# Conditioned transformer block with self-attention, top-k cross-attention, gated MLP and final attention

A Trainium2 kernel in raw Bass, and a series of changes to it. Each change is traced through the code, then its result is given.

The kernel handles 16 batch items in 4 iterations of 4 slots, and each iteration runs 12 attention phases (SELF, CROSS, LAST for each slot) of 4 units, one unit being 4 heads. In each step PE scores one unit, transposes the weights of an earlier one and multiplies a still earlier one by the padded values and by columns of ones; the DVE finds row maxima or the top entries and divides by the sums, ScalarE computes the exponentials and copies transposes out of PSUM, and Pool masks the CROSS weights. The dense parts (normalisation, projections, gated MLP, skips) are placed at fixed steps by `PLAN` and `AHEAD`, the latter for work of the following iteration, and share two PSUM banks. All ordering between engines is by explicit semaphores, whose counts are computed from the iteration, the unit or phase number and the part numbers in `NTH` and `DENSE`.

## The inputs

The reference program's inputs, by name, type and shape:

~~~text
x: float32 [16, 128, 256]
cond_1024: float32 [16, 256]
ctx_1024: float32 [16, 128, 256]
L0_xcond_w_ada: float32 [256, 2304]
L0_xcond_b_ada: float32 [2304]
L0_xcond_w_qkv: float32 [256, 768]
L0_xcond_b_qkv: float32 [768]
L0_xcond_w_so: float32 [256, 256]
L0_xcond_b_so: float32 [256]
L0_xcond_w_q: float32 [256, 256]
L0_xcond_b_q: float32 [256]
L0_xcond_w_kv: float32 [256, 512]
L0_xcond_b_kv: float32 [512]
L0_xcond_w_co: float32 [256, 256]
L0_xcond_b_co: float32 [256]
L0_xcond_w_m1: float32 [256, 2048]
L0_xcond_b_m1: float32 [2048]
L0_xcond_w_m2: float32 [1024, 256]
L0_xcond_b_m2: float32 [256]
L1_xcond_Wq: float32 [256, 256]
L1_xcond_bq: float32 [256]
L1_xcond_Wkv: float32 [256, 512]
L1_xcond_bkv: float32 [512]
L1_xcond_Wp: float32 [256, 256]
L1_xcond_bp: float32 [256]
L1_xcond_Wss_q: float32 [256, 512]
L1_xcond_bss_q: float32 [512]
L1_xcond_Wss_kv: float32 [256, 512]
L1_xcond_bss_kv: float32 [512]
~~~

## The kernel

This version passes the check below. Parts that the changes do not touch are left out, as marked.

~~~python
from contextlib import ExitStack
import concourse.bass as bass
from concourse import mybir
F32 = mybir.dt.float32
ALU = mybir.AluOpType
ACT = mybir.ActivationFunctionType
AX = mybir.AxisListType
P = 128
B = 16
C = 256
CK = C // P
H = 16
D = C // H
HC = P // D
HID = 1024
HB = HID // P
SLOTS = 4
ITERS = B // SLOTS
QH = 4
PHASES = 3 * SLOTS
UNITS = PHASES * (H // QH)
RING = 6
FILLS = PHASES // RING
GONE = -(2.0 ** 127)
SELF, CROSS, LAST, MLP, CTX = range(5)
LNS = {SELF: 1e-6, CROSS: 1e-6, MLP: 1e-6, LAST: 1e-5, CTX: 1e-5}
NMOD = 4 * len(LNS)
NBIAS = 18 + 4 + 4 + 4 + 2 + 2 + 2 + 2 + 16
SCORE_AHEAD, TURN_LAG, SUM_LAG, O_LAG = 1, 3, 4, 5
SCORE_BANKS, TURN_BANKS, DENSE_BANKS = 3, 2, 2
EARLY, ON_TIME, LATE = range(3)
def dve_order(part):
    if part[0] in ("norm", "glu"):
        return EARLY
    return LATE if part[0] == "kv" or part[0] == "q" and part[1] != LAST else ON_TIME
PLAN, AHEAD = {}, {}
def _put(step, *part):
    if step < 0:
        AHEAD.setdefault(step + UNITS, []).append(part)
    else:
        PLAN.setdefault(step, []).append(part)
for _s in range(SLOTS):
    _first = 4 * _s
    for _step, *_part in (
            (-8, "stats", SELF), (-6, "norm", SELF), (-6, "turn", SELF), (-5, "kv", SELF), (-5, "q", SELF),
            (5, "skip", SELF), (8, "out", SELF), (8, "stats", CROSS), (9, "skip", CROSS), (10, "norm", CROSS),
            (10, "turn", CROSS), (12, "q", CROSS), (5, "stats", CTX),
            (7, "norm", CTX), (7, "turn_ctx", CTX), (9, "kv", CROSS), (18, "kv", LAST)):
        _put(_first + _step, *_part, _s)
    _first += 4 * SLOTS
    for _step, *_part in (
            (8, "out", CROSS), (8, "stats", MLP), (9, "norm", MLP), (9, "turn", MLP), (9, "skip", MLP),
            (10, "up", 0), (11, "glu", 0), (11, "up", 1), (12, "glu", 1), (12, "out", MLP),
            (12, "stats", LAST), (13, "norm", LAST), (13, "turn", LAST), (13, "skip", LAST),
            (14, "q", LAST), (24, "out", LAST)):
        _put(_first + _step, *_part, _s)
STEPS = range(-SCORE_AHEAD, max(max(PLAN), UNITS + O_LAG - 1) + 1)
DENSE_USES = {"q": 1, "kv": 1, "turn": 1, "turn_ctx": 1, "out": 1, "up": 2}
NTH, COUNT = {}, {}
for _plan in (AHEAD, PLAN):
    for _t in sorted(_plan):
        for _part in _plan[_t]:
            _sort = {"turn_ctx": "turn"}.get(_part[0], _part[0])
            NTH[_part] = COUNT.get(_sort, 0)
            COUNT[_sort] = NTH[_part] + 1
# ... lines 66 to 70 left out
DENSE, DENSE_FIRST, N_DENSE, N_FIRST = {}, {}, 0, 0
# ... lines 72 to 85 left out
GATE = {SELF: 0, CROSS: 1, MLP: 2}
N_OUT = COUNT["out"]
WEIGHTS = {("out", SELF): ("so",), ("kv", CROSS): ("kv",), ("q", CROSS): ("q",), ("out", CROSS): ("co",),
           ("up", 0): ("m1",), ("out", MLP): ("m2",), ("kv", LAST): ("lkv",), ("q", LAST): ("lq",),
           ("out", LAST): ("lp",)}
SCALED = {("q", CROSS): 2, ("q", LAST): 3}
KV_ORDER = [part[1:] for part in sorted((q for q in NTH if q[0] == "kv"), key=NTH.get)]
QUERY_BIAS = {SELF: 26, CROSS: 30, LAST: 34}
KEY_BIAS = {SELF: 28, CROSS: 32, LAST: 36}
def block_kernel(nc, a, out):
    with ExitStack() as ctx:
        def sb(name, *shape):
            return ctx.enter_context(nc.sbuf_tensor(name, list(shape), F32))
        def bank(name):
            return ctx.enter_context(nc.psum_tensor(name, [P, 512], F32))
        def sem(name):
            return ctx.enter_context(nc.semaphore(name))
# ... lines 103 to 134 left out
        ln_stats = sb("ln_stats", P, 4, 6)
        ln_mv = sb("ln_mv", P, 4, 2)
        ln_var = sb("ln_var", P, 4, 1)
        ln_rstd = sb("ln_rstd", P, 4, 1)
        h_t = sb("h_t", P, SLOTS, CK, P)
        ctx_t = sb("ctx_t", P, 1, CK, P)
        ctx_norm_t = sb("ctx_norm_t", P, 3, CK, P)
        q_t = sb("q_t", P, RING, CK, P)
        k_t = sb("k_t", P, 3, CK, P)
        k_blocks = sb("k_blocks", P, RING, CK, HC, P)
        v_pad = sb("v_pad", P, RING, H // 2, 2, 32)
        neg_max = sb("neg_max", P, 4, QH)
        probs = sb("probs", P, 4, QH, P)
        left = sb("left", P, 4, QH, P)
        top8 = sb("top8", P, 2, QH, 8)
        probs_t = sb("probs_t", P, 3, QH, P)
        inv_sum = sb("inv_sum", P, CK, P)
        o_t = sb("o_t", P, CK, P)
        lin_a = sb("lin_a", P, 2, 4, P)
        tanh_a = sb("tanh_a", P, 2, 4, P)
        half_b = sb("half_b", P, 2, 4, P)
        glu = sb("glu", P, HB, P)
        gate_rows = glu[0:B].rearrange("p j t -> p (j t)")[:, 0:3 * C]
        gates_dram = nc.dram_tensor("gates_dram", (B, 3 * C), F32).ap()
        FIRST = 2
        arena = k_blocks[:, FIRST:].rearrange("p r c h t -> p (r c h t)")
        NADA = 9 * C
# ... lines 162 to 213 left out
        tanh_done = sem("tanh_done")
        half_b_done = sem("half_b_done")
        silu_done = sem("silu_done")
        glu_done = sem("glu_done")
        dense_ready = sem("dense_ready")
        dense_free = [sem(f"dense_free{n}") for n in range(DENSE_BANKS)]
        scores_ready = sem("scores_ready")
        topk_step = sem("topk_step")
        scored = sem("scored")
        left_ready = sem("left_ready")
        probs_ready = sem("probs_ready")
        mask_done = sem("mask_done")
        top_ready = sem("top_ready")
        turned = sem("turned")
        probs_t_ready = sem("probs_t_ready")
        o_ready = sem("o_ready")
        inv_done = sem("inv_done")
        o_t_ready = sem("o_t_ready")
        block = ctx.enter_context(nc.Block())
        def phase_of(kind, s):
            return SLOTS * kind + s
        @block.sync
        def _(sp):
            def chunks(w):
                return w.rearrange("(c p) n -> p c n", p=P)
            def rows(v):
                return v.rearrange("(c p) -> c p", p=P)
            sp.dma_start(cond, a["cond_1024"]).then_inc(cond_loaded, 16)
            at = 0
# ... lines 243 to 263 left out
            def place_k(part, i):
                r = phase_of(*part[1:]) % RING
                sp.wait_ge(k_ready, i * COUNT["kv"] + NTH[part] + 1)
                for h in range(HC):
                    rows_h = slice(D * h, D * h + D)
                    sp.dma_start(k_blocks[rows_h, r, :, h, :], k_t[rows_h, NTH[part] % 3]).then_inc(k_placed[r], 16)
# ... lines 270 to 273 left out
            for key, dst, src in (("kv", w_kv, "L0_xcond_w_kv"), ("so", w_so, "L0_xcond_w_so"),
                                  ("q", w_q, "L0_xcond_w_q"), ("lq", l_q, "L1_xcond_Wq")):
                sp.dma_start(dst[:], chunks(a[src])).then_inc(w_loaded[key], 16)
            sp.wait_ge(blocks_zeroed, 1)
            for t in sorted(AHEAD):
# ... lines 279 to 284 left out
            for key, dst, src in (("lkv", l_kv, "L1_xcond_Wkv"),
                                  ("m1", w_m1, "L0_xcond_w_m1"), ("co", w_co, "L0_xcond_w_co"),
                                  ("m2", w_m2, "L0_xcond_w_m2"), ("lp", l_p, "L1_xcond_Wp")):
                sp.dma_start(dst[:], chunks(a[src])).then_inc(w_loaded[key], 16)
            sp.wait_ge(setup_dve, 9)
            sp.dma_start(gates_dram, gate_rows).then_inc(gates_stored, 16)
# ... lines 291 to 295 left out
            def body(i, more):
                for t in STEPS:
                    for part in PLAN.get(t, ()):
                        name, kind, s = part
                        nxt = (i + 1) * SLOTS + s
                        if name == "kv":
                            place_k(part, i)
                            if kind == CROSS and more:
                                sp.dma_start(ctx_in[:, s, :], a["ctx_1024"][nxt]).then_inc(ctx_loaded[s], 16)
                        if name == "out":
                            if kind == LAST or more:
                                sp.wait_ge(x_done, i * N_OUT + NTH[part] + 1)
                                sp.sem_inc(sp_passed, 1)
                            if kind == LAST:
                                sp.dma_start(out[i * SLOTS + s], x_mid[:, s, :]).then_inc(y_stored, 16)
                            if kind == SELF and more:
                                sp.dma_start(x_in[:, s, :], a["x"][nxt]).then_inc(x_loaded[s], 16)
                            if kind == MLP and more:
                                sp.dma_start(gates[:, s, :], gates_dram[nxt].partition_broadcast(P)).then_inc(gates_loaded[s], 16)
                    for part in AHEAD.get(t, ()) if more else ():
                        if part[0] == "kv":
                            place_k(part, i + 1)
                sp.wait_ge(y_stored, (i + 1) * 16 * SLOTS)
                sp.sem_inc(y_gone, 1)
# ... lines 320 to 323 left out
        def _(pool):
            nc.gpsimd.memset(ident[:], 0.0).then_inc(ident_step, 1)
            pool.wait_ge(ident_step, 1)
            nc.gpsimd.affine_select(out=ident[:], in_=ident[:], compare_op=ALU.not_equal, fill=1.0,
                                    base=0, pattern=[[-1, P]], channel_multiplier=1).then_inc(consts_ready, 1)
            nc.gpsimd.memset(minus_half[:], -0.5)
            nc.gpsimd.memset(v_pad[:], 0.0)
            nc.gpsimd.memset(one_cols[:], 0.0).then_inc(ident_step, 1)
            pool.wait_ge(ident_step, 2)
            nc.gpsimd.memset(one_cols[:, 0, 0:D], 1.0)
            nc.gpsimd.memset(one_cols[:, 1, D:2 * D], 1.0).then_inc(consts_ready, 1)
            nc.gpsimd.memset(k_blocks[:, 0:FIRST], 0.0).then_inc(blocks_zeroed, 1)
            def scale_query(kind):
                key, w = {SELF: "qkv", CROSS: "q", LAST: "lq"}[kind], w_query[kind]
                pool.wait_ge(w_loaded[key], 16)
                nc.gpsimd.tensor_scalar(w, w, 0.25, 1.0, ALU.mult, ALU.mult).then_inc(w_scaled, 1)
            pool.wait_ge(consts_ready, 2)
            scale_query(SELF)
            def dense_part(part, i, base, round_, n_dense):
                name, kind, s = part
                n = NTH[part]
                if name == "stats":
                    pool.wait_ge(stats_done, i * COUNT["stats"] + n + 1)
                    pool.sem_inc(pool_passed, 1)
                    nc.gpsimd.tensor_scalar(ln_var[:, n % 4], ln_mv[:, n % 4, 1:2], LNS[kind], 1.0,
                                            ALU.add, ALU.mult).then_inc(var_done, 1)
                    pool.wait_ge(var_done, i * COUNT["stats"] + n + 1)
                    nc.gpsimd.tensor_tensor(ln_rstd[:, n % 4], ln_var[:, n % 4], minus_half[:],
                                            ALU.pow).then_inc(rstd_done, 1)
                if name == "skip":
                    x_old = x_in if kind == SELF else x_mid
                    if kind == SELF:
                        pool.wait_ge(x_loaded[s], (i + 1) * 16)
                        pool.wait_ge(gates_loaded[s], (i + 1) * 16)
                    else:
                        before = {CROSS: SELF, MLP: CROSS, LAST: MLP}[kind]
                        pool.wait_ge(x_done, i * N_OUT + NTH["out", before, s] + 1)
                    bias = b_out[:, {SELF: 0, CROSS: 1, LAST: 2, MLP: 3}[kind], :]
                    if s == 0:
                        pool.wait_ge(b_out_loaded, 4 * 16)
                    if kind in GATE:
                        g = gates[:, s, GATE[kind] * C:(GATE[kind] + 1) * C]
                        nc.gpsimd.tensor_tensor(x_skip[:, s, :], bias, g, ALU.mult).then_inc(skip_part, 1)
                        m = n - sum(1 for q in PLAN_SKIPS_LAST if q < n)
                        pool.wait_ge(skip_part, i * (COUNT["skip"] - SLOTS) + m + 1)
                        bias = x_skip[:, s, :]
                    nc.gpsimd.tensor_tensor(x_skip[:, s, :], x_old[:, s, :], bias,
                                            ALU.add).then_inc(skip_ready, 1)
                if name == "glu":
                    pool.wait_ge(silu_done, i * COUNT["glu"] + n + 1)
                    pool.wait_ge(half_b_done, i * COUNT["glu"] + n + 1)
                    nc.gpsimd.tensor_tensor(glu[:, 4 * kind:4 * kind + 4], tanh_a[:, n % 2],
                                            half_b[:, n % 2], ALU.mult).then_inc(glu_done, 1)
            def dense_parts(i, t, more, early):
                for part in PLAN.get(t, ()):
                    if (part[0] in ("stats", "glu")) == early:
                        dense_part(part, i, i * N_DENSE, i * (N_DENSE // DENSE_BANKS),
                                   (DENSE if more else DENSE_LAST)[part])
                for part in AHEAD.get(t, ()) if more else ():
                    if (part[0] in ("stats", "glu")) == early:
                        dense_part(part, i + 1, i * N_DENSE, i * (N_DENSE // DENSE_BANKS), DENSE[part])
            def body(i, more):
                for t in STEPS:
                    dense_parts(i, t, more, True)
                    if 0 <= t < UNITS and SLOTS * 4 <= t < 2 * SLOTS * 4:
                        n = t - SLOTS * 4
                        pool.wait_ge(left_ready, i * 4 * SLOTS + n + 1)
                        pool.sem_inc(pool_passed, 1)
                        nc.gpsimd.tensor_scalar(left[:, t % 4], left[:, t % 4], GONE, None,
                                                ALU.is_equal).then_inc(mask_done, 1)
                        pool.wait_ge(mask_done, i * 4 * SLOTS + n + 1)
                        pool.wait_ge(probs_ready, i * UNITS + t + 1)
                        nc.gpsimd.tensor_tensor(left[:, t % 4], left[:, t % 4], probs[:, t % 4],
                                                ALU.mult).then_inc(top_ready, 1)
                    dense_parts(i, t, more, False)
            for t in sorted(AHEAD):
                for part in AHEAD[t]:
                    dense_part(part, 0, 0, 0, DENSE_FIRST[part])
            scale_query(CROSS)
            pool.wait_ge(setup_dve, 9)
            nc.gpsimd.memset(k_blocks[:, FIRST:FIRST + 2], 0.0).then_inc(blocks_zeroed, 1)
            scale_query(LAST)
            with pool.Fori(0, ITERS - 1) as i:
                body(i, True)
            body(ITERS - 1, False)
        @block.scalar
        def _(act):
            act.wait_ge(cond_loaded, 16)
            nc.scalar.activation(cond_tanh, cond, ACT.Tanh, scale=0.5).then_inc(setup_act, 1)
            def dense_part(part, i, base, round_, n_dense):
                name, kind, s = part
                n = n_dense
                if name in ("turn", "turn_ctx"):
# ... lines 417 to 432 left out
                    e.then_inc(h_ready, 1)
                    act.wait_ge(h_ready, i * 2 * COUNT["turn"] + 2 * NTH[part] + 2)
                    act.sem_inc(dense_free[n % DENSE_BANKS], 1)
                if name == "up":
# ... lines 437 to 448 left out
            def dense_parts(i, t, more):
                for part in PLAN.get(t, ()):
                    dense_part(part, i, i * N_DENSE, i * (N_DENSE // DENSE_BANKS),
                               (DENSE if more else DENSE_LAST)[part])
                for part in AHEAD.get(t, ()) if more else ():
                    dense_part(part, i + 1, i * N_DENSE, i * (N_DENSE // DENSE_BANKS), DENSE[part])
            def body(i, more):
                for t in STEPS:
                    u = t - TURN_LAG
                    if 0 <= u < UNITS:
                        act.wait_ge(turned, i * UNITS + u + 1)
                        nc.scalar.copy(probs_t[:, u % 3].rearrange("p h t -> p (h t)"),
                                       turn_bank[u % TURN_BANKS][:]).then_inc(probs_t_ready, 1)
                    if 0 <= t < UNITS:
                        act.wait_ge(scored, i * UNITS + t + 1)
                        for h in range(QH):
                            e = nc.scalar.activation(probs[:, t % 4, h], score_bank[t % SCORE_BANKS][:, P * h:P * h + P],
                                                     ACT.Exp, bias=neg_max[:, t % 4, h:h + 1])
                        e.then_inc(probs_ready, 1)
                    dense_parts(i, t, more)
            for t in sorted(AHEAD):
                for part in AHEAD[t]:
                    dense_part(part, 0, 0, 0, DENSE_FIRST[part])
            act.wait_ge(consts_ready, 2)
            act.wait_ge(setup_dve, 9)
            zero = one_cols[:, 0, D:D + 1]
            for r in range(FIRST + 2, RING):
                nc.scalar.copy(k_blocks[:, r].rearrange("p c h t -> p (c h t)"),
                               zero.broadcast_to([P, CK * HC * P])).then_inc(blocks_zeroed, 1)
            with act.Fori(0, ITERS - 1) as i:
                body(i, True)
            body(ITERS - 1, False)
        @block.vector
        def _(dve):
            dve.wait_ge(setup_act, 1)
            nc.vector.scalar_tensor_tensor(out=cond_silu, in0=cond_tanh, scalar=1.0, in1=cond,
                                           op0=ALU.add, op1=ALU.mult).then_inc(setup_dve, 1)
            dve.wait_ge(setup_dve, 1)
            nc.vector.tensor_scalar(cond_silu, cond_silu, 0.5, None, ALU.mult).then_inc(setup_dve, 1)
            dve.wait_ge(setup_pe, 1)
            nc.vector.tensor_copy(bias_cols[:], dense_bank[0][:, 0:NBIAS]).then_inc(setup_dve, 1)
# ... lines 490 to 501 left out
            nc.vector.tensor_scalar(bias_cols[:, 46:46 + HB], bias_cols[:, 46:46 + HB], 0.5, None,
                                    ALU.mult).then_inc(setup_dve, 1)
            dve.wait_ge(setup_pe, 2)
            nc.vector.tensor_copy(silu_t[:].rearrange("p c b -> p (c b)"),
# ... lines 506 to 541 left out
            def dense_part(part, i, base, round_, n_dense):
# ... lines 543 to 545 left out
                if name == "stats":
# ... lines 547 to 553 left out
                    else:
                        before = {CROSS: SELF, MLP: CROSS, LAST: MLP}[kind]
                        dve.wait_ge(x_done, i * N_OUT + NTH["out", before, s] + 1)
                    nc.vector.bn_stats(ln_stats[:, m % 4], src).then_inc(bn_done, 1)
                    dve.wait_ge(bn_done, i * COUNT["stats"] + m + 1)
                    dve.sem_inc(dve_passed, 1)
                    nc.vector.bn_aggr(ln_mv[:, m % 4], ln_stats[:, m % 4]).then_inc(stats_done, 1)
                if name == "norm":
                    src = {SELF: x_in, CTX: ctx_in}.get(kind, x_mid)[:, s, :]
                    dve.wait_ge(rstd_done, i * COUNT["stats"] + NTH["stats", kind, s] + 1)
                    g = NTH["stats", kind, s] % 4
                    nc.vector.tensor_scalar(x_norm[:, m % 3], src, ln_mv[:, g, 0:1], ln_rstd[:, g, 0:1],
                                            ALU.subtract, ALU.mult).then_inc(norm_done, 1)
                if name == "q":
                    r = phase_of(kind, s) % RING
                    b = bias_cols[:, QUERY_BIAS[kind]:QUERY_BIAS[kind] + CK]
                    dve.wait_ge(dense_ready, base + n + 1)
                    nc.vector.tensor_tensor(q_t[:, r], d[:, 0:C].rearrange("p (c t) -> p c t", t=P),
                                            b.unsqueeze(2).broadcast_to([P, CK, P]), ALU.add).then_inc(q_ready, 1)
                    dve.wait_ge(q_ready, i * COUNT["q"] + m + 1)
                    dve.sem_inc(dense_free[n % DENSE_BANKS], 1)
                if name == "kv":
# ... lines 576 to 581 left out
                    nc.vector.tensor_tensor(k_t[:, m % 3], d[:, 0:C].rearrange("p (c t) -> p c t", t=P),
                                            b.unsqueeze(2).broadcast_to([P, CK, P]), ALU.add).then_inc(k_ready, 1)
                    v = v_pad[:, r].rearrange("p g a j -> p (g a j)").rearrange("p (g w) -> p g w", w=64)
                    for odd in range(2):
# ... lines 586 to 588 left out
                    e.then_inc(v_ready, 1)
                    dve.wait_ge(v_ready, i * COUNT["kv"] + m + 1)
                    dve.sem_inc(dense_free[n % DENSE_BANKS], 1)
                if name == "out":
                    dve.wait_ge(dense_ready, base + n + 1)
                    skip = i * COUNT["skip"] + NTH["skip", kind, s] + 1
                    if kind == LAST:
                        dve.wait_ge(skip_ready, skip)
                        nc.vector.tensor_tensor(x_mid[:, s, :], d[:, 0:C], x_skip[:, s, :],
                                                ALU.add).then_inc(x_done, 1)
                        dve.wait_ge(x_done, i * N_OUT + m + 1)
                        dve.sem_inc(dense_free[n % DENSE_BANKS], 1)
                    else:
                        g = gates[:, s, GATE[kind] * C:(GATE[kind] + 1) * C]
                        dve.wait_ge(gates_loaded[s], (i + 1) * 16)
                        nc.vector.tensor_tensor(gated[:], d[:, 0:C], g, ALU.mult).then_inc(dense_free[n % DENSE_BANKS], 1)
                        dve.wait_ge(dense_free[n % DENSE_BANKS], round_ + n // DENSE_BANKS + 2)
                        dve.wait_ge(skip_ready, skip)
                        if kind == SELF:
                            dve.wait_ge(y_gone, i + 1)
                        nc.vector.tensor_tensor(x_mid[:, s, :], gated[:], x_skip[:, s, :],
                                                ALU.add).then_inc(x_done, 1)
                if name == "up":
                    dve.wait_ge(dense_ready, base + n + 1)
                    b = bias_cols[:, 38 + 4 * kind:42 + 4 * kind]
                    nc.vector.tensor_tensor(lin_a[:, m % 2], d[:].rearrange("p (j t) -> p j t", t=P),
                                            b.unsqueeze(2).broadcast_to([P, 4, P]), ALU.add).then_inc(lin_a_done, 1)
                    dve.wait_ge(lin_a_done, i * COUNT["up"] + m + 1)
                    dve.sem_inc(dense_free[n % DENSE_BANKS], 1)
                if name == "glu":
                    dve.wait_ge(tanh_done, i * COUNT["glu"] + m + 1)
                    nc.vector.scalar_tensor_tensor(
                        out=tanh_a[:, m % 2].rearrange("p j t -> p (j t)"),
                        in0=tanh_a[:, m % 2].rearrange("p j t -> p (j t)"), scalar=1.0,
                        in1=lin_a[:, m % 2].rearrange("p j t -> p (j t)"),
                        op0=ALU.add, op1=ALU.mult).then_inc(silu_done, 1)
            def dense_parts(i, t, more, when):
                for part in PLAN.get(t, ()):
                    if dve_order(part) == when:
                        dense_part(part, i, i * N_DENSE, i * (N_DENSE // DENSE_BANKS),
                                   (DENSE if more else DENSE_LAST)[part])
                for part in AHEAD.get(t, ()) if more else ():
                    if dve_order(part) == when:
                        dense_part(part, i + 1, i * N_DENSE, i * (N_DENSE // DENSE_BANKS), DENSE[part])
            def body(i, more):
                for t in STEPS:
                    dense_parts(i, t, more, EARLY)
                    u = t - O_LAG
                    if 0 <= u < UNITS and u % 4 == 3:
                        ph = u // 4
                        dve.wait_ge(o_ready, i * PHASES + ph + 1)
                        nc.vector.reciprocal(inv_sum[:], o_view[:, :, 1]).then_inc(inv_done, 1)
                        dve.wait_ge(inv_done, i * PHASES + ph + 1)
                        nc.vector.tensor_tensor(o_t[:], o_view[:, :, 0], inv_sum[:], ALU.mult).then_inc(o_t_ready, 1)
                    if 0 <= t < UNITS:
                        dve.wait_ge(scores_ready, i * UNITS + t + 1)
                        dve.sem_inc(dve_passed, 1)
                        if t // (4 * SLOTS) == CROSS:
                            top_k(i, t)
                        else:
                            nc.vector.tensor_reduce(neg_max[:, t % 4], score_bank[t % SCORE_BANKS][:].rearrange("p (h t) -> p h t", t=P),
                                                    AX.X, ALU.max, negate=True).then_inc(scored, 1)
                    dense_parts(i, t - 1, more, LATE)
                    dense_parts(i, t, more, ON_TIME)
            for t in sorted(AHEAD):
                for part in AHEAD[t]:
                    dense_part(part, 0, 0, 0, DENSE_FIRST[part])
            dve.wait_ge(setup_pe, 4)
            nc.vector.tensor_tensor(to_mod[:, 4:], mod_psum[:, 4:], mod_bias[:, 4:].unsqueeze(2).broadcast_to([P, NMOD - 4, B]),
                                    ALU.add).then_inc(setup_dve, 1)
            dve.wait_ge(gate_bias_loaded, 16)
            dve.wait_ge(setup_pe, 5)
            nc.vector.tensor_tensor(gate_rows[:, 0:2 * C], score_bank[1][0:B, :], gate_bias[:, 0:2 * C],
                                    ALU.add).then_inc(setup_dve, 1)
            nc.vector.tensor_tensor(gate_rows[:, 2 * C:3 * C], score_bank[2][0:B, 0:C], gate_bias[:, 2 * C:3 * C],
# ... lines 664 to 669 left out
        def _(pe):
            pe.wait_ge(consts_ready, 1)
            pe.wait_ge(rows_loaded, 9 * 16)
            nc.tensor.transpose(dense_bank[0][:, 0:NBIAS], bias_rows[:], ident[0:NBIAS, 0:NBIAS]).then_inc(setup_pe, 1)
            pe.wait_ge(setup_dve, 2)
            for c in range(CK):
# ... lines 676 to 678 left out
            def modulate(first, w):
                for j, block_w in enumerate(w, first):
                    for c in range(CK):
                        e = nc.tensor.matmul(score_bank[0][:, B * j:B * j + B], block_w[:, c], silu_t[:, c],
                                             start=(c == 0), stop=(c == CK - 1))
                return e
            def ada_blocks(k):
                return [w_ada[:, :, C * m + P * c:C * m + P * c + P] for m in (3 * k + 1, 3 * k) for c in range(CK)]
# ... lines 687 to 690 left out
            def dense_part(part, i, base, round_, n_dense):
# ... lines 692 to 701 left out
                if name == "turn":
                    pe.wait_ge(norm_done, i * COUNT["norm"] + NTH["norm", kind, s] + 1)
                    g = NTH["norm", kind, s] % 3
                    for c in range(CK):
                        e = nc.tensor.transpose(d[:, P * c:P * c + P], x_norm[:, g, P * c:P * c + P], ident[:])
                    e.then_inc(dense_ready, 1)
                if name == "turn_ctx":
                    pe.wait_ge(norm_done, i * COUNT["norm"] + NTH["norm", kind, s] + 1)
                    g = NTH["norm", kind, s] % 3
                    for c in range(CK):
# ... lines 712 to 715 left out
                if name == "q":
                    pe.wait_ge(h_ready, (i * COUNT["turn"] + NTH["turn", kind, s] + 1) * 2)
                    for j in range(CK):
                        for c in range(CK):
# ... lines 720 to 722 left out
                if name == "kv":
                    src = {SELF: h_t[:, s], CROSS: ctx_t[:, 0], LAST: ctx_norm_t[:, s % 3]}[kind]
                    turn = ("turn", SELF, s) if kind == SELF else ("turn_ctx", CTX, s)
                    pe.wait_ge(h_ready, (i * COUNT["turn"] + NTH[turn] + 1) * 2)
                    for j in range(CK):
                        for c in range(CK):
# ... lines 729 to 734 left out
                if name == "out" and kind != MLP:
                    pe.wait_ge(o_t_ready, i * PHASES + phase_of(kind, s) + 1)
                    for c in range(CK):
                        e = nc.tensor.matmul(d[:, 0:C], o_t[:, c], w_out[kind][:, c],
                                             start=(c == 0), stop=(c == CK - 1))
                    e.then_inc(dense_ready, 1)
                if name == "up":
                    if kind == 0:
                        pe.wait_ge(h_ready, (i * COUNT["turn"] + NTH["turn", MLP, s] + 1) * 2)
                    for lin in range(2):
                        d = dense_bank[(n + lin) % DENSE_BANKS]
# ... lines 746 to 753 left out
                if name == "out" and kind == MLP:
                    for j in range(HB):
                        if j % 4 == 0:
                            pe.wait_ge(glu_done, i * COUNT["glu"] + NTH["glu", j // 4, s] + 1)
                        e = nc.tensor.matmul(d[:, 0:C], glu[:, j], w_m2[:, j],
                                             start=(j == 0), stop=(j == HB - 1))
                    e.then_inc(dense_ready, 1)
            def dense_parts(i, t, more):
                for part in PLAN.get(t, ()):
                    dense_part(part, i, i * N_DENSE, i * (N_DENSE // DENSE_BANKS),
                               (DENSE if more else DENSE_LAST)[part])
                for part in AHEAD.get(t, ()) if more else ():
                    dense_part(part, i + 1, i * N_DENSE, i * (N_DENSE // DENSE_BANKS), DENSE[part])
            def body(i, more):
                for t in STEPS:
                    u = t - TURN_LAG
                    if 0 <= u < UNITS:
                        if u // (4 * SLOTS) == CROSS:
                            pe.wait_ge(top_ready, i * 4 * SLOTS + u - 4 * SLOTS + 1)
                            src = left
                        else:
                            pe.wait_ge(probs_ready, i * UNITS + u + 1)
                            src = probs
                        if u >= TURN_BANKS:
                            pe.wait_ge(probs_t_ready, i * UNITS + u - TURN_BANKS + 1)
                        for h in range(QH):
                            e = nc.tensor.transpose(turn_bank[u % TURN_BANKS][:, P * h:P * h + P], src[:, u % 4, h], ident[:])
                        e.then_inc(turned, 1)
                    u = t + SCORE_AHEAD
                    if 0 <= u < UNITS:
                        ph, c, blk = u // 4, u % 4 // 2, 4 * (u % 2)
                        kind, s, r = ph // SLOTS, ph % SLOTS, ph % RING
                        if u % 4 == 0:
                            pe.wait_ge(q_ready, i * COUNT["q"] + NTH["q", kind, s] + 1)
                            pe.wait_ge(k_placed[r], i * FILLS * 16 * HC + 16 * HC * (ph // RING + 1))
                        if u >= SCORE_BANKS:
                            pe.wait_ge(probs_ready, i * UNITS + u - SCORE_BANKS + 1)
                        nc.tensor.matmul(score_bank[u % SCORE_BANKS][:], q_t[:, r, c],
                                         k_blocks[:, r, c, blk:blk + 4].rearrange("p h t -> p (h t)"),
                                         start=True, stop=True).then_inc(scores_ready, 1)
                    u = t - SUM_LAG
                    if 0 <= u < UNITS:
                        ph, c = u // 4, u % 4 // 2
                        kind, s, r = ph // SLOTS, ph % SLOTS, ph % RING
                        if u % 4 == 0:
                            pe.wait_ge(v_ready, i * COUNT["kv"] + NTH["kv", kind, s] + 1)
                            if ph:
                                pe.wait_ge(o_t_ready, i * PHASES + ph)
                        pe.wait_ge(probs_t_ready, i * UNITS + u + 1)
                        for what in range(2):
                            for g in range(2):
                                lane = 32 * (2 * (u % 2) + g)
                                for odd in range(2):
                                    w = v_pad[:, r, 2 * (u % 4) + g, odd] if what == 0 else one_cols[:, odd]
                                    e = nc.tensor.matmul(o_view[lane:lane + 32, c, what], w, probs_t[:, u % 3, 2 * g + odd],
                                                         start=(odd == 0), stop=(odd == 1))
                        if u % 4 == 3:
                            e.then_inc(o_ready, 1)
                    dense_parts(i, t, more)
            for t in sorted(AHEAD):
                for part in AHEAD[t]:
                    if part == ("turn", SELF, 1):
                        for k in range(1, 3):
                            pe.wait_ge(ada_loaded[k], 16)
                            modulate(4 * k, ada_blocks(k))
                    dense_part(part, 0, 0, 0, DENSE_FIRST[part])
            pe.wait_ge(ss_loaded, 2 * 16)
            modulate(12, [w[:, :, P * c:P * c + P] for w in (ss_q, ss_kv) for c in range(4)]).then_inc(setup_pe, 1)
            for k in range(3):
                dst = score_bank[1][0:B, C * k:C * k + C] if k < 2 else score_bank[2][0:B, 0:C]
                for c in range(CK):
                    e = nc.tensor.matmul(dst, silu_t[:, c], w_ada[:, c, C * (3 * k + 2):C * (3 * k + 3)],
# ... lines 826 to 832 left out
PLAN_SKIPS_LAST = [NTH["skip", LAST, s] for s in range(SLOTS)]
_INS = ["x", "cond_1024", "ctx_1024", "L0_xcond_w_ada", "L0_xcond_b_ada", "L0_xcond_w_qkv", "L0_xcond_b_qkv",
# ... lines 835 to 838 left out
def kernel(**inputs):
# ... lines 840 to 845 left out
    for name in _INS:
        arr = np.ascontiguousarray(inputs[name])
        arrays[f"in_{name}"] = arr
        aps[name] = nc.dram_tensor(f"in_{name}", arr.shape, _mybir.dt.from_np(arr.dtype), kind="ExternalInput").ap()
    out = nc.dram_tensor("out_y", (B, P, C), F32, kind="ExternalOutput").ap()
# ... lines 851 to 854 left out
~~~

## The check

Each version is built for the chip and then run in the instruction-level simulator with its race detector on. The run must end, and the outputs must be finite and agree with the reference within bounds. A version can fail by a data race (a PSUM bank conflict among them), a semaphore race, a deadlock, NaN or inf, wrong values, a read of memory that it has not written, or a refusal by the build. The simulator fills memory that was never written with NaN and refuses most reads of bytes that still belong to an earlier tile.

## Change 1, to the kernel above

~~~diff
--- before.py
+++ after.py
@@ -637,9 +637,12 @@
                     if 0 <= u < UNITS and u % 4 == 3:
                         ph = u // 4
                         dve.wait_ge(o_ready, i * PHASES + ph + 1)
-                        nc.vector.reciprocal(inv_sum[:], o_view[:, :, 1]).then_inc(inv_done, 1)
-                        dve.wait_ge(inv_done, i * PHASES + ph + 1)
-                        nc.vector.tensor_tensor(o_t[:], o_view[:, :, 0], inv_sum[:], ALU.mult).then_inc(o_t_ready, 1)
+                        if ph // SLOTS == CROSS:
+                            nc.vector.reciprocal(inv_sum[:], o_view[:, :, 1]).then_inc(inv_done, 1)
+                            dve.wait_ge(inv_done, i * SLOTS + ph % SLOTS + 1)
+                            nc.vector.tensor_tensor(o_t[:], o_view[:, :, 0], inv_sum[:], ALU.mult).then_inc(o_t_ready, 1)
+                        else:
+                            nc.vector.tensor_copy(o_t[:], o_view[:, :, ph % 2]).then_inc(o_t_ready, 1)
                     if 0 <= t < UNITS:
                         dve.wait_ge(scores_ready, i * UNITS + t + 1)
                         dve.sem_inc(dve_passed, 1)
~~~

The change keeps the reciprocal and multiply for CROSS phases and, in SELF and LAST phases, copies `o_view[:, :, ph % 2]` straight into `o_t`. Two things are to be checked: whether `o_view[:, :, ph % 2]` holds the `v_pad` products in every phase that copies it, and whether the attention weights behind `o_t` are divided by their row sums in SELF and LAST phases.

PE is untouched: in each of the 12 phases `what` = 0 puts the `v_pad` products in slot 0 and `what` = 1 puts the `one_cols` products in slot 1. `ph % 2` is 0 in phases 0, 2, 8 and 10, and 1 in phases 1, 3, 9 and 11. In those last four, `o_t` receives row sums, which contain no value vector at all.

In the other four, slot 0 does hold the products. The weights come from `ACT.Exp` with bias `neg_max`; a row's largest entry is 1, so its 128 entries add up to between 1 and 128. The only division by that sum is the multiply by `inv_sum`, which now runs in CROSS phases alone. Phases 0, 2, 8 and 10 pass undivided products to the output projection.

Phase 0's undivided copy is met first, at step 8. The faults fall on different slots, even `s` and odd `s`, so neither hides the other. `o_t_ready` still rises once per phase and `inv_done` four times per iteration, as awaited, so the run ends with wrong outputs.

Verdict: it gives wrong values.

Result: the version gave wrong values.

~~~text
output 0 (16, 128, 256): relative error 9.014e-01 (under 2e-2 is asked for); farthest at (1, 1, 49): 82.49736785888672 for -28.29114532470703
~~~

## Change 2, to the kernel above

~~~diff
--- before.py
+++ after.py
@@ -144,6 +144,7 @@
         k_blocks = sb("k_blocks", P, RING, CK, HC, P)
         v_pad = sb("v_pad", P, RING, H // 2, 2, 32)
         neg_max = sb("neg_max", P, 4, QH)
+        row_sum = sb("row_sum", P, 4, QH)
         probs = sb("probs", P, 4, QH, P)
         left = sb("left", P, 4, QH, P)
         top8 = sb("top8", P, 2, QH, 8)
@@ -223,7 +224,8 @@
         left_ready = sem("left_ready")
         probs_ready = sem("probs_ready")
         mask_done = sem("mask_done")
-        top_ready = sem("top_ready")
+        inv_row_done = sem("inv_row_done")
+        weights_ready = sem("weights_ready")
         turned = sem("turned")
         probs_t_ready = sem("probs_t_ready")
         o_ready = sem("o_ready")
@@ -385,6 +387,13 @@
             def body(i, more):
                 for t in STEPS:
                     dense_parts(i, t, more, True)
+                    u = t - 1
+                    if 0 <= u < UNITS and u // (4 * SLOTS) != CROSS:
+                        n = u if u < 4 * SLOTS else u - 4 * SLOTS
+                        pool.wait_ge(inv_row_done, i * (UNITS - 4 * SLOTS) + n + 1)
+                        nc.gpsimd.tensor_tensor(probs[:, u % 4], probs[:, u % 4],
+                                                row_sum[:, u % 4].unsqueeze(2).broadcast_to([P, QH, P]),
+                                                ALU.mult).then_inc(weights_ready, 1)
                     if 0 <= t < UNITS and SLOTS * 4 <= t < 2 * SLOTS * 4:
                         n = t - SLOTS * 4
                         pool.wait_ge(left_ready, i * 4 * SLOTS + n + 1)
@@ -394,7 +403,7 @@
                         pool.wait_ge(mask_done, i * 4 * SLOTS + n + 1)
                         pool.wait_ge(probs_ready, i * UNITS + t + 1)
                         nc.gpsimd.tensor_tensor(left[:, t % 4], left[:, t % 4], probs[:, t % 4],
-                                                ALU.mult).then_inc(top_ready, 1)
+                                                ALU.mult).then_inc(weights_ready, 1)
                     dense_parts(i, t, more, False)
             for t in sorted(AHEAD):
                 for part in AHEAD[t]:
@@ -463,7 +472,8 @@
                         act.wait_ge(scored, i * UNITS + t + 1)
                         for h in range(QH):
                             e = nc.scalar.activation(probs[:, t % 4, h], score_bank[t % SCORE_BANKS][:, P * h:P * h + P],
-                                                     ACT.Exp, bias=neg_max[:, t % 4, h:h + 1])
+                                                     ACT.Exp, bias=neg_max[:, t % 4, h:h + 1],
+                                                     accum_out=row_sum[:, t % 4, h:h + 1])
                         e.then_inc(probs_ready, 1)
                     dense_parts(i, t, more)
             for t in sorted(AHEAD):
@@ -637,9 +647,12 @@
                     if 0 <= u < UNITS and u % 4 == 3:
                         ph = u // 4
                         dve.wait_ge(o_ready, i * PHASES + ph + 1)
-                        nc.vector.reciprocal(inv_sum[:], o_view[:, :, 1]).then_inc(inv_done, 1)
-                        dve.wait_ge(inv_done, i * PHASES + ph + 1)
-                        nc.vector.tensor_tensor(o_t[:], o_view[:, :, 0], inv_sum[:], ALU.mult).then_inc(o_t_ready, 1)
+                        if ph // SLOTS == CROSS:
+                            nc.vector.reciprocal(inv_sum[:], o_view[:, :, 1]).then_inc(inv_done, 1)
+                            dve.wait_ge(inv_done, i * SLOTS + ph % SLOTS + 1)
+                            nc.vector.tensor_tensor(o_t[:], o_view[:, :, 0], inv_sum[:], ALU.mult).then_inc(o_t_ready, 1)
+                        else:
+                            nc.vector.tensor_copy(o_t[:], o_view[:, :, 0]).then_inc(o_t_ready, 1)
                     if 0 <= t < UNITS:
                         dve.wait_ge(scores_ready, i * UNITS + t + 1)
                         dve.sem_inc(dve_passed, 1)
@@ -648,6 +661,10 @@
                         else:
                             nc.vector.tensor_reduce(neg_max[:, t % 4], score_bank[t % SCORE_BANKS][:].rearrange("p (h t) -> p h t", t=P),
                                                     AX.X, ALU.max, negate=True).then_inc(scored, 1)
+                    u = t - 1
+                    if 0 <= u < UNITS and u // (4 * SLOTS) != CROSS:
+                        dve.wait_ge(probs_ready, i * UNITS + u + 1)
+                        nc.vector.reciprocal(row_sum[:, u % 4], row_sum[:, u % 4]).then_inc(inv_row_done, 1)
                     dense_parts(i, t - 1, more, LATE)
                     dense_parts(i, t, more, ON_TIME)
             for t in sorted(AHEAD):
@@ -768,12 +785,8 @@
                 for t in STEPS:
                     u = t - TURN_LAG
                     if 0 <= u < UNITS:
-                        if u // (4 * SLOTS) == CROSS:
-                            pe.wait_ge(top_ready, i * 4 * SLOTS + u - 4 * SLOTS + 1)
-                            src = left
-                        else:
-                            pe.wait_ge(probs_ready, i * UNITS + u + 1)
-                            src = probs
+                        pe.wait_ge(weights_ready, i * UNITS + u + 1)
+                        src = left if u // (4 * SLOTS) == CROSS else probs
                         if u >= TURN_BANKS:
                             pe.wait_ge(probs_t_ready, i * UNITS + u - TURN_BANKS + 1)
                         for h in range(QH):
@@ -800,7 +813,7 @@
                             if ph:
                                 pe.wait_ge(o_t_ready, i * PHASES + ph)
                         pe.wait_ge(probs_t_ready, i * UNITS + u + 1)
-                        for what in range(2):
+                        for what in range(2 if kind == CROSS else 1):
                             for g in range(2):
                                 lane = 32 * (2 * (u % 2) + g)
                                 for odd in range(2):
~~~

The change sums SELF and LAST rows through `accum_out`, scales `probs` by the inverted `row_sum` on Pool, and signals all phases through `weights_ready`. Two things are to be checked: whether `weights_ready` reaches `i * UNITS + u + 1` only once unit `u`'s weights are final, and whether slot `u % 4` of `row_sum` and `probs` is rewritten only after its last reader.

Pool raises `weights_ready` once per unit: a SELF or LAST unit `u` at step `u` + 1, a CROSS unit `t` at step `t`. Step 16 issues unit 15 before unit 16, and unit 32 follows at step 33, so the 48 increments keep unit order. A Q7 core finishes its share of one instruction before the next (the Trainium skill, "GPSIMD Engine Reference"), so the order holds on completion. Each scaling waits on `inv_row_done`, 32 per iteration with `n` = `u` or `u` - 16. That reciprocal waited on `probs_ready`, raised by the unit's fourth `ACT.Exp`, whose `accum_out` fills the last sum.

Slot `u % 4` is next written by the exponentials of unit `u` + 4. In that step ACT first waits until `turned` is i * 48 + u + 2. PE transposes unit `u` only after its `weights_ready`, so the reciprocal, the scaling and the transpose are over. Step 50 awaits the 48th `turned`, covering the next iteration. CROSS units never read `row_sum`; SELF and LAST copy slot 0, the one PE writes.

Verdict: it passes the check.

Result: the version passed the check.

## Change 3, to the kernel above

~~~diff
--- before.py
+++ after.py
@@ -43,8 +43,8 @@
     _first = 4 * _s
     for _step, *_part in (
             (-8, "stats", SELF), (-6, "norm", SELF), (-6, "turn", SELF), (-5, "kv", SELF), (-5, "q", SELF),
-            (5, "skip", SELF), (8, "out", SELF), (8, "stats", CROSS), (9, "skip", CROSS), (10, "norm", CROSS),
-            (10, "turn", CROSS), (12, "q", CROSS), (5, "stats", CTX),
+            (3, "skip", SELF), (8, "out", SELF), (9, "stats", CROSS), (10, "skip", CROSS), (11, "norm", CROSS),
+            (11, "turn", CROSS), (12, "q", CROSS), (5, "stats", CTX),
             (7, "norm", CTX), (7, "turn_ctx", CTX), (9, "kv", CROSS), (18, "kv", LAST)):
         _put(_first + _step, *_part, _s)
     _first += 4 * SLOTS
~~~

The change schedules `skip` SELF two steps earlier and the CROSS `stats`, `skip`, `norm` and `turn` parts one step later. Two things are to be checked: whether `skip` SELF writes `x_skip[:, s]` only after the previous iteration's `out` LAST has read it, and whether the `n % 4` slots of `ln_mv` and `ln_rstd` keep the CROSS statistics until `norm` reads them.

SELF `skip` now writes `x_skip[:, s, :]` at step 4s + 3. The slot's previous reader, `("out", LAST, s)`, stands at step 4s + 40 of the iteration before, and after its add the DVE passes `dve.wait_ge(x_done, i * N_OUT + m + 1)`. At step 0 Pool waits on `stats_done` for `("stats", SELF, 2)`, `n` = 2. The DVE raises that count in its own step 0, behind step 52 of the iteration before. All four LAST adds are finished before Pool reaches step 3.

`NTH` still numbers CROSS `stats` 5, 7, 9 and 11, so they use slots 1, 3, 1 and 3; CTX has 4, 6, 8 and 10, in slots 0 and 2. The CROSS writes come at steps 9, 13, 17 and 21, and `norm` reads them at steps 11, 15, 19 and 23. The next writers of those slots are numbers 9, 11, 13 and 15, at steps 17, 21, 28 and 32, each behind the reading `norm` on the DVE and behind the wait on `bn_done`, whose increment comes from a `bn_stats` issued after that `norm`. Pool rewrites an `ln_rstd` slot only after that later `stats_done`, so each `norm` meets its own statistics.

Verdict: it passes the check.

Result: the version passed the check.

## Change 4, on top of change 2

~~~diff
--- before.py
+++ after.py
@@ -652,7 +652,7 @@
                             dve.wait_ge(inv_done, i * SLOTS + ph % SLOTS + 1)
                             nc.vector.tensor_tensor(o_t[:], o_view[:, :, 0], inv_sum[:], ALU.mult).then_inc(o_t_ready, 1)
                         else:
-                            nc.vector.tensor_copy(o_t[:], o_view[:, :, 0]).then_inc(o_t_ready, 1)
+                            nc.vector.tensor_copy(o_t[:], o_view[:, :, ph % 2]).then_inc(o_t_ready, 1)
                     if 0 <= t < UNITS:
                         dve.wait_ge(scores_ready, i * UNITS + t + 1)
                         dve.sem_inc(dve_passed, 1)
@@ -818,7 +818,8 @@
                                 lane = 32 * (2 * (u % 2) + g)
                                 for odd in range(2):
                                     w = v_pad[:, r, 2 * (u % 4) + g, odd] if what == 0 else one_cols[:, odd]
-                                    e = nc.tensor.matmul(o_view[lane:lane + 32, c, what], w, probs_t[:, u % 3, 2 * g + odd],
+                                    place = what if kind == CROSS else ph % 2
+                                    e = nc.tensor.matmul(o_view[lane:lane + 32, c, place], w, probs_t[:, u % 3, 2 * g + odd],
                                                          start=(odd == 0), stop=(odd == 1))
                         if u % 4 == 3:
                             e.then_inc(o_ready, 1)
~~~

The change makes SELF and LAST phases write their value products to `o_view` slot `ph % 2` and copy `o_t` from that slot. Two things are to be checked: whether PE's `place` and the DVE's copy name the same slot in every phase, and whether the `o_t_ready` wait keeps PE from writing `o_view` before the previous phase has been read, CROSS boundaries included.

PE and the DVE each form `ph = u // 4`, so a phase has one number on both engines. In SELF and LAST `what` is only 0 and `place` is `ph % 2`: slots 0, 1, 0, 1 for phases 0 to 3 and again for phases 8 to 11, the slots the DVE copies. Four units with `g` = 0 and 1 reach all four 32-partition lanes for both `c`, so the copied slot is whole. In CROSS `place` is `what`, and the reciprocal and multiply read slots 1 and 0. A matmul with `start` clears written-bits, not data (the Trainium skill, "PSUM — Partial Sum Buffer"), and each two-matmul group ends before the next opens.

Before the first unit of a phase PE runs `pe.wait_ge(o_t_ready, i * PHASES + ph)`. Phase 4 needs 4 counts, the fourth from phase 3's copy; phase 8 needs 8, the eighth from phase 7's multiply, which itself waited on `inv_done`. Phase 0 has no such wait, but PE's `("out", LAST, 3)` at step 52 already awaited count 12 of the iteration before. No slot is overwritten unread.

Verdict: it passes the check.

Result: the version passed the check.

## Change 5, on top of change 2

~~~diff
--- before.py
+++ after.py
@@ -472,8 +472,7 @@
                         act.wait_ge(scored, i * UNITS + t + 1)
                         for h in range(QH):
                             e = nc.scalar.activation(probs[:, t % 4, h], score_bank[t % SCORE_BANKS][:, P * h:P * h + P],
-                                                     ACT.Exp, bias=neg_max[:, t % 4, h:h + 1],
-                                                     accum_out=row_sum[:, t % 4, h:h + 1])
+                                                     ACT.Exp, bias=neg_max[:, t % 4, h:h + 1])
                         e.then_inc(probs_ready, 1)
                     dense_parts(i, t, more)
             for t in sorted(AHEAD):
~~~

The change drops the `accum_out` operand from the `ACT.Exp` activations and leaves every other use of `row_sum` in place. Two things are to be checked: whether CROSS phases take their sums from `o_view[:, :, 1]` without needing `row_sum`, and whether `row_sum[:, u % 4]` holds the sums of `probs[:, u % 4]` when the DVE's `reciprocal` reads it.

In CROSS phases PE still runs `range(2)`, so the `one_cols` matmuls fill `o_view[:, :, 1]`. The DVE's CROSS branch takes `inv_sum` from that slot, and Pool's CROSS multiply uses `left` and `probs` only. CROSS needs nothing from `row_sum`.

In the version it starts from, `row_sum` has two writers: `accum_out` on the `ACT.Exp` and the DVE's in-place `nc.vector.reciprocal(row_sum[:, u % 4], row_sum[:, u % 4])`. With `accum_out` gone, the only writer left first reads its own operand. In iteration 0 the DVE reaches it at step 1 with `u` = 0, after `dve.wait_ge(probs_ready, i * UNITS + u + 1)`. That wait is satisfied, since the fourth exponential still raises `probs_ready`, but the four exponentials of unit 0 have written `probs` alone. Slot 0 of `row_sum` has never been written when it is read.

On a chip the fault would be real as well: Pool multiplies `probs` by these inverses in every SELF and LAST unit, so the weights would be scaled by whatever the buffer held.

Verdict: it reads memory that it has not written, or goes out of bounds.

Result: the version read memory that it had not written, or went out of bounds.

~~~text
RuntimeError: Attempt to read data for sbuf tensor row_sum (id: 46) accessed memory that's uninitialized
~~~
